# A change to a kernel

A Trainium2 kernel in raw Bass. Each change is traced through the code before it is run; then its result is given, and at the end why.

## The kernel

This version passes the check below. Parts that the changes do not touch are left out, as marked.

~~~python
from contextlib import ExitStack
import concourse.bass as bass
from concourse import mybir
F32 = mybir.dt.float32
F32R = mybir.dt.float32r
I32 = mybir.dt.int32
U32 = mybir.dt.uint32
ALU = mybir.AluOpType
ACT = mybir.ActivationFunctionType
AX = mybir.AxisListType
P = 128
NB, NPATCH, NTXT, D, F, NE = 16, 36, 32, 256, 1024, 8
SEQ = 1 + NPATCH + NTXT
T = NB * SEQ
PATCH = 768
EPS = 1e-5
KD = D // P
KF = F // P
TOK = 96
NTOK = NB * NPATCH // TOK
KP = PATCH // P
GB = 4
NG = NB // GB
GT = GB * SEQ
QSCALE = 1.0 / 16.0
NT = -(-T // P)
# ... lines 27 to 33 left out
TILES = (2 * T - NE) // P + NE
XW = D + 5
C_TOK, C_EXP, C_GATE = D, D + 1, D + 3
CAP = -(-T // P)
RING = 3
EW = 2 * KD * F
UPW = KD * F
NX = NE + 1
S_VALID, S_RANK, S_THR, S_TILE = 0, NT, NT + NE, NT + NE + CAP
S_TOK = S_TILE + TILES
S_ONE = S_TOK + NT + 1
NSMALL = S_ONE + NE
def fusion_layer(nc, patches, txt, cls_token, cls_pos, ln1_gb, tok_w, tok_bias, ln2_g, ln2_b,
                 wq, wk, wv, w_up, w_dn, router_w, c_mats, c_small, c_pe, c_rope, out):
    ctx = ExitStack()
    early = ExitStack()
    shared = ExitStack()
    def sb(name, shape, dt=F32, where=ctx, side="left"):
        return where.enter_context(nc.sbuf_tensor(name, shape, dt, side=side))
    def sem(name):
        return ctx.enter_context(nc.semaphore(name))
    img_d = nc.dram_tensor("img_tokens", [NB * NPATCH, D], F32).ap()
    h2_d = nc.dram_tensor("h_after_attention", [T, D], F32).ap()
    slots_d = nc.dram_tensor("slots", [TILES * P, XW], F32).ap()
    with ctx:
# ... lines 59 to 64 stand in the diff
        stage = sb("stage", [P, 2, UPW])
        gact = sb("gact", [P, 2, SN])
        hT_n = sb("hT_n", [P, 2, KD, TPAD], F32R, shared, "right")
        hid = sb("hid", [P, 2, KF, SN], F32R, shared, "right")
# ... lines 69 to 71 left out
        rtab = sb("rtab", [P, 4, NE])
# ... lines 73 to 75 left out
        etab = sb("etab", [P, TILES])
        ecmp = sb("ecmp", [P, TILES * NE])
        eplace = sb("eplace", [1, TILES], I32)
        ekeep = sb("ekeep", [1, 2, TILES])
        ytab = sb("ytab", [1, 2, TILES])
        additions = sb("additions", [1, TILES], I32)
        tend_int = sb("tend_int", [1, NE], I32)
        slot_i = sb("slot_i", [P, 2, NT], I32)
        rw = sb("rw", [P, KD, NE])
        lturn = sb("lturn", [NE, TPAD])
        rws = sb("rws", [P, 2, KD, NE], F32R)
        st2 = sb("st2", [P, NT, 6])
        mv2 = sb("mv2", [P, NT, 2])
        rs2 = sb("rs2", [P, NT])
        h2f = sb("h2f", [P, NBUF_FLAT, D])
        ring0_pad = early.enter_context(nc.sbuf_tensor("ring0_pad", [P, 2 * EW], F32))
        xp = sb("xp", [TOK, NTOK, PATCH], where=early)
        tw = sb("tw", [P, KP, D], where=early)
        lngb = sb("lngb", [P, 2, KP], where=early)
        xT = sb("xT", [P, 2, KP, TOK], where=early)
        tt = sb("tt", [TOK, 3, D], where=early)
        pe = sb("pe", [TOK, NTOK, D], where=early)
        vecs = sb("vecs", [TOK, 3, D], where=early)
        tst = sb("tst", [TOK, 2 * NTOK, 12], where=early)
        tmv = sb("tmv", [TOK, 2 * NTOK, 2], where=early)
        trs = sb("trs", [TOK, 2 * NTOK], where=early)
# ... lines 102 to 107 stand in the diff
        ast = sb("ast", [SEQ, NG, GB, 6], where=early)
# ... lines 109 to 115 stand in the diff
        sc = sb("sc", [SEQ, GB, SEQ], where=early)
        pr = sb("pr", [SEQ, GB, SEQ], where=early)
        asm = sb("asm", [SEQ, 3, GB], where=early)
        prT = sb("prT", [SEQ, GB, SEQ], where=early)
        vv = xp[0:SEQ, 0:3, :].rearrange("p n w -> p (n w)")[:, 0:2 * GB * D].rearrange(
            "p (u b d) -> p u b d", u=2, b=GB)
        early.close()
        ring = sb("ring", [P, RING, 2, EW], F32R)
        xg = sb("xg", [P, 2, XW])
        xgT = sb("xgT", [P, 2, 2, KD, P], F32R)
        hg = sb("hg", [P, 2, F])
        hgT = sb("hgT", [P, 2, 2, KF, P], F32R, side="right")
        gate = sb("gate", [P, TILES])
        junk = sb("junk", [P, 2, 2])
        dest = sb("dest", [P, TILES], I32)
        y_all = sb("y_all", [P, TILES, D], side="right")
        ps = ctx.enter_context(nc.psum_tensor("ps", [P, 8, 512], F32))
        patches_in = [sem(f"patches_in{i}") for i in range(NTOK)]
        tok_w_in, tok_vec_in, consts_in = sem("tok_w_in"), sem("tok_vec_in"), sem("consts_in")
# ... lines 135 to 140 stand in the diff
        cls_ready, first_in = sem("cls_ready"), sem("first_in")
        pe_in, rope_in, text_in = sem("pe_in"), sem("rope_in"), sem("text_in")
# ... lines 143 to 149 stand in the diff
        a_pv, a_h2 = sem("a_pv"), sem("a_h2")
        h2_out = [sem(f"h2_out{i}") for i in range(NG)]
        f_in = [sem(f"f_in{i}") for i in range(NBUF_FLAT)]
        f_stats, f_rstd, f_normed, f_base, f_tr, f_hi, f_lo = (
            sem(n) for n in ("f_stats", "f_rstd", "f_normed", "f_base", "f_tr", "f_hi", "f_lo"))
        pads, rws_ready, logits = sem("pads"), sem("rws_ready"), sem("logits")
        l_turned, l_taken = sem("l_turned"), sem("l_taken")
        r_sub, r_exp, r_mask, r_prefix, r_slots, r_tiles = (
            sem(n) for n in ("r_sub", "r_exp", "r_mask", "r_prefix", "r_slots", "r_tiles"))
        slot_free = sem("slot_free")
        empty_row = sem("empty_row")
        slots_init, slots_out = sem("slots_init"), sem("slots_out")
        w_in = [sem(f"w_in{i}") for i in range(2)]
        w_free, w_ready = sem("w_free"), sem("w_ready")
        s_up, s_act, s_hi, s_lo, s_down, s_base = (
            sem(n) for n in ("s_up", "s_act", "s_hi", "s_lo", "s_down", "s_base"))
        x_in = [sem(f"x_in{i}") for i in range(2)]
# ... lines 167 to 172 stand in the diff
            return [i for i in range(NT) if needs[i] == g]
        flat_bank = [2 + i % 2 if needs[i] < NG - 1 else 4 + 2 * (i % 2) for i in range(NT)]
        hidden_bank, turned_bank = 2, 0
        up_bank, down_bank = (2, 3), (0, 1, 5)
        block = ctx.enter_context(nc.Block())
        def run_steps(eng, step):
            for s in range(-1, 3):
                step(s, s % 2, first=True, x=s >= 0, tr=s >= 0)
            pairs = (TILES - 2 - 3) // 2
# ... lines 182 to 184 left out
            for s in range(3 + 2 * pairs, TILES + 1):
                step(s, s % 2, x=s + 2 < TILES, up=s + 1 < TILES, tr=s < TILES)
        @block.sync
        def _(sp):
            for i in range(NTOK):
                sp.dma_start(xp[:, i, :], patches[TOK * i:TOK * (i + 1), :]).then_inc(patches_in[i], 16)
            for n, v in enumerate((tok_bias, ln2_g, ln2_b)):
                sp.dma_start(vecs[:, n, :], v.partition_broadcast(TOK)).then_inc(tok_vec_in, 16)
            sp.dma_start(clsr[:, 0, :], cls_token).then_inc(cls_in, 16)
            sp.dma_start(clsr[:, 1, :], cls_pos).then_inc(cls_in, 16)
            sp.dma_start(pe[:, :, :], c_pe).then_inc(pe_in, 16)
            sp.dma_start(h[1 + NPATCH:SEQ, :, :], txt.rearrange("b s d -> s b d")).then_inc(text_in, 16)
            for n, w in enumerate((wq, wk)):
                sp.dma_start(wqk[:, n, :, :], w.rearrange("(k p) d -> p k d", p=P)).then_inc(attn_w_in, 16)
            sp.dma_start(wvs[:, :, :], wv.rearrange("(k p) d -> p k d", p=P)).then_inc(attn_w_in, 16)
            sp.dma_start(rope[:, :, :], c_rope).then_inc(rope_in, 16)
            sp.dma_start(small[:, :], c_small).then_inc(consts_in, 16)
            sp.dma_start(rw[:, :, :], router_w.rearrange("(k p) e -> p k e", p=P)).then_inc(router_in, 16)
            sp.wait_ge(cls_ready, 1)
            sp.dma_start(h[0:1, :, :], clsr[0:1, 2:3, :].to_broadcast([1, NB, D])).then_inc(text_in, 16)
            g = 0
            for i in range(NTOK):
                sp.wait_ge(t_done, i + 1)
                sp.dma_start(img_d[TOK * i:TOK * (i + 1), :], tt[:, i % 3, :]).then_inc(img_out[i], 16)
                while g < NG and NPATCH * GB * (g + 1) <= TOK * (i + 1):
# ... lines 210 to 216 left out
            sp.dma_start(slots_d.rearrange("(t p) w -> p t w", p=P),
                         gact[:, 0:1, 0:XW].to_broadcast([P, TILES, XW])).then_inc(slots_init, 16)
            sp.dma_start(out[T:T + P, :], gact[:, 0, 0:D]).then_inc(slots_init, 16)
            for g in range(NG):
                sp.wait_ge(a_h2, g + 1)
                sp.dma_start(h2_d[GT * g:GT * (g + 1), :].rearrange("(b s) d -> s b d", s=SEQ),
# ... lines 223 to 235 left out
            for t in range(2):
                sp.dma_start(xg[:, t, :], slots_d[P * t:P * (t + 1), :]).then_inc(x_in[t], 16)
            with sp.Fori(0, (TILES - 3) // 2) as i:
                for c in range(2):
                    sp.wait_ge(x_tr, 2 * i + (1 + c))
                    sp.wait_ge(x_meta, 2 * i + (1 + c))
                    sp.dma_start(xg[:, c, :], slots_d[bass.ds(2 * P * i + P * (2 + c), P), :]).then_inc(x_in[c], 16)
            t = TILES - 1
            sp.wait_ge(x_tr, t - 1)
            sp.wait_ge(x_meta, t - 1)
            sp.dma_start(xg[:, t % 2, :], slots_d[P * t:P * (t + 1), :]).then_inc(x_in[t % 2], 16)
            sp.wait_ge(y_out, 16 * TILES)
        @block.gpsimd
        def _(pool):
            link_count = [0]
            def link(ins):
                link_count[0] += 1
                ins.then_inc(s_pool, 1)
                pool.wait_ge(s_pool, link_count[0])
# ... lines 255 to 259 left out
            def tiles_before(x):
                return pool.value_load(tend_int[0:1, x - 1:x], min_val=0, max_val=TILES)
            def split(x, part, c0, c1):
                pool.wait_ge(w_in[part], 16 * (x + 1))
                hi, lo = (ring[:, x % RING, v, UPW * part + c0:UPW * part + c1] for v in range(2))
                link(nc.gpsimd.tensor_scalar(hi, stage[:, part, c0:c1], 1.0, 0.0, ALU.mult, ALU.add))
                return nc.gpsimd.tensor_tensor(lo, stage[:, part, c0:c1], hi.bitcast(F32), ALU.subtract)
            def turn_done(x):
                pool.wait_ge(w_free, 2 * x + 2)
                pool.sem_inc(w_ready, 4)
            def prepare_half(x, part):
                if x > RING and part == 0:
                    pool.wait_ge(ffn_done, tiles_before(x - RING) + 1)
                    pool.sem_inc(slot_free, 1)
                elif x == RING and part == 0:
                    pool.wait_ge(ffn_done, 1)
                split(x, part, 0, UPW).then_inc(w_free, 1)
                if part == 1:
# ... lines 278 to 283 stand in the diff
            def attention_root(g):
                pool.wait_ge(a_stats, g + 1)
                root(ars[:, g, :], amv[:, g, :, 1], SEQ, a_rstd)
            for k in range(NTOK + 4):
                if k < NTOK:
                    pool.wait_ge(t_stats, k + 1)
                    root(trs[:, k:k + 1], tmv[:, k, 1:2], TOK, t_rstd)
                if k == NTOK + 3:
# ... lines 292 to 304 stand in the diff
                i = k - 3
                if 0 <= i < NTOK:
# ... lines 307 to 312 stand in the diff
                    load_weights(k - 1)
            def attention_sin(g):
                if g == 0:
# ... lines 316 to 318 left out
                for n in (1, 0):
                    pool.wait_ge(a_qks, 2 * g + 2 - n)
                    last = nc.gpsimd.tensor_tensor(
                        qsin[:, n, :, :].rearrange("p w (b s) -> p (w b) s", b=GB),
                        qks[:, n, :, :].rearrange("p w (b s) -> p (w b) s", b=GB),
                        rope[:, 1:2, :].to_broadcast([P, 2 * GB, SEQ]), ALU.mult)
# ... lines 325 to 329 left out
            def flat_bases(g):
                for i in flat_tiles_after(g):
                    pool.wait_ge(f_normed, i + 1)
                    r = ROWS[i]
                    nc.gpsimd.tensor_tensor(base[0:r, i, :], h2f[0:r, i % NBUF_FLAT, :], hx[0:r, i, 0:D],
                                            ALU.add).then_inc(f_base, 1)
            def shared_piece(n):
                part = n // 2
                last = split(0, part, UPW // 2 * (n % 2), UPW // 2 * (n % 2 + 1))
                if n % 2:
                    last.then_inc(w_free, 1)
                    if n == 3:
                        turn_done(0)
                    load_weights(part + 2)
            attention_root(2)
            attention_sin(0)
            shared_piece(0)
            attention_root(3)
            for g in range(NG):
                if g + 1 < NG:
                    attention_sin(g + 1)
                if g < 3:
# ... lines 352 to 368 left out
                        slots_d, bass.IndirectOffsetOnAxis(ap=slot_i[0:ROWS[i], k, i:i + 1].bitcast(U32), axis=0),
                        hx[0:ROWS[i], i, :], None).then_inc(slots_out, 16)
            for x in range(2, NX):
# ... lines 372 to 378 stand in the diff
                    pool.sem_inc(rows_free, 1)
                pool.wait_ge(y_ready, t + 1)
                pool.indirect_dma_start(out, bass.IndirectOffsetOnAxis(ap=dest[:, t:t + 1].bitcast(U32), axis=0),
                                        y_all[:, t, :], None, compute_op=ALU.add).then_inc(y_out, 16)
        @block.scalar
        def _(act):
# ... lines 385 to 390 stand in the diff
                if i >= 2:
                    act.wait_ge(t_mm, i - 1)
                for c in range(KP):
                    last = nc.scalar.activation(xT[:, i % 2, c, :],
                                                ps[:, 2 * (i % 2) + c // 3, TOK * (c % 3):TOK * (c % 3 + 1)],
                                                ACT.Identity, bias=lngb[:, 1, c:c + 1], scale=lngb[:, 0, c:c + 1])
                last.then_inc(t_aff, 1)
            def attention_norm(g):
                act.wait_ge(a_rstd, g + 1)
                act.wait_ge(a_norm_in, g + 1)
                if g >= 1:
                    act.wait_ge(a_tr, g)
                for b in range(GB):
                    last = nc.scalar.activation(hn[:, b, :], h[:, GB * g + b, :], ACT.Identity,
                                                bias=anb[:, g, b:b + 1], scale=ars[:, g, b:b + 1])
                last.then_inc(a_normed, 1)
            def attention_copy(g):
# ... lines 408 to 414 stand in the diff
                    act.wait_ge(a_sin, 2 * g)
                    act.wait_ge(a_rope, g)
                for n in (1, 0):
                    nc.scalar.activation(qks[:, n, :, :], ps[:, 2 + 2 * n:4 + 2 * n, 0:GT], ACT.Copy).then_inc(a_qks, 1)
            def attention_values(g):
# ... lines 420 to 422 left out
                nc.scalar.activation(vv[:, g % 2, :, :].rearrange("p (a b) d -> p a (b d)", a=2),
                                     ps[0:SEQ, 6:8, :], ACT.Copy).then_inc(a_vs, 1)
            def attention_exp(g):
                act.wait_ge(a_sub, g + 1)
                if g >= 1:
                    act.wait_ge(a_pT, g)
                nc.scalar.activation(pr[:, :, :], sc[:, :, :], ACT.Exp, scale=QSCALE).then_inc(a_exp, 1)
            def flat_high(tiles):
                for i in tiles:
                    act.wait_ge(f_tr, i + 1)
                    nc.scalar.activation(hT_n[:, 0, :, P * i:P * i + ROWS[i]],
                                         ps[:, flat_bank[i], 0:KD * P].rearrange("p (k t) -> p k t", k=KD)[:, :, 0:ROWS[i]],
                                         ACT.Copy).then_inc(f_hi, 1)
            attention_norm(0)
            attention_copy(0)
            attention_norm(1)
            attention_halves(0)
            attention_values(0)
# ... lines 441 to 449 stand in the diff
                    attention_copy(g + 2)
                if g + 1 < NG:
                    flat_high(flat_tiles_after(g - 1))
# ... lines 453 to 462 left out
            def logits_copy(q):
                act.wait_ge(l_turned, q + 1)
                nc.scalar.activation(lturn[:, SN * q:SN * (q + 1)], ps[0:NE, 7, 0:SN], ACT.Copy).then_inc(l_taken, 1)
# ... lines 466 to 477 left out
            def x_high(s, c, first=False):
                act.wait_ge(x_tr, s + 3)
                if not (first and s < 0):
                    act.wait_ge(e_up, 2 * s + 2)
                nc.scalar.activation(xgT[:, c, 0, :, :], ps[:, 4, 0:KD * P].rearrange("p (k t) -> p k t", k=KD),
                                     ACT.Copy).then_inc(x_hi, 1)
            for s in (-2, -1):
                x_high(s, s % 2, first=True)
# ... lines 486 to 490 left out
            def step(s, c, first=False, x=True, up=True, tr=True):
                if x:
                    x_high(s, c, first)
                if up:
                    if not (first and s < 1):
# ... lines 496 to 500 left out
                if tr:
                    if not (first and s < 2):
                        act.wait_ge(ffn_done, s)
                    for half in range(2):
                        act.wait_ge(e_tr, 2 * s + (1 + half))
                        nc.scalar.activation(hgT[:, c, 0, 4 * half:4 * half + 4, :],
                                             ps[:, turned_bank + half, :].rearrange("p (k t) -> p k t", k=4),
                                             ACT.Copy).then_inc(e_hi, 1)
            run_steps(act, step)
        @block.tensor
        def _(te):
            def transpose(o, i, n):
                return nc.tensor.transpose(o, i, ident[0:n, 0:n])
            def ring_place(turn):
                return nc.s_assert_within(turn % 4, 0, RING - 1,
                                          skip_runtime_bounds_check_because="eplace is made of a place in the ring")
            te.wait_ge(first_in, 32)
            def tok_transposes(i):
# ... lines 519 to 521 left out
                for c in range(KP):
                    last = transpose(ps[:, 2 * (i % 2) + c // 3, TOK * (c % 3):TOK * (c % 3 + 1)],
                                     xp[:, i, P * c:P * (c + 1)], TOK)
                last.then_inc(t_tr, 1)
            def tok_product(i):
# ... lines 527 to 529 left out
                for c in range(KP):
                    last = nc.tensor.matmul(ps[0:TOK, 4 + i % 2, 0:D], xT[:, i % 2, c, :], tw[:, c, :],
                                            start=c == 0, stop=c == KP - 1)
                last.then_inc(t_mm, 1)
            tok_transposes(0)
            te.wait_ge(tok_w_in, 16)
            for i in range(NTOK):
                if i + 1 < NTOK:
                    tok_transposes(i + 1)
                tok_product(i)
# ... lines 540 to 546 stand in the diff
                    for c in range(KD):
# ... lines 548 to 574 stand in the diff
                te.wait_ge(a_vs, g + 1)
                for b in range(GB):
                    for c in range(KD):
                        last = nc.tensor.matmul(ps[0:SEQ, 7, SEQ * b:SEQ * (b + 1)], qk[:, c, 0, SEQ * b:SEQ * (b + 1)],
                                                qk[:, c, 1, SEQ * b:SEQ * (b + 1)], start=c == 0, stop=c == KD - 1)
                last.then_inc(a_scores, 1)
            def attention_probs(g):
                te.wait_ge(a_exp, g + 1)
                for b in range(GB):
                    last = transpose(ps[0:SEQ, 6, SEQ * b:SEQ * (b + 1)], pr[:, b, :], SEQ)
# ... lines 585 to 591 stand in the diff
                last.then_inc(a_pv, 1)
            def flat_transposes(tiles):
                for i in tiles:
                    te.wait_ge(f_normed, i + 1)
# ... lines 596 to 598 left out
                        te.wait_ge(a_pTs, NG)
                    if i >= 2:
                        te.wait_ge(f_lo, i - 1)
                    for c in range(KD):
# ... lines 603 to 608 stand in the diff
                    te.wait_ge(x_lo, s + 2)
                for k in range(KD):
                    last = transpose(ps[:, 4, P * k:P * (k + 1)], xg[:, c, P * k:P * (k + 1)], P)
                last.then_inc(x_tr, 1)
            def split_product(o, pairs):
                for n, (a, b) in enumerate(pairs):
                    nc.tensor.matmul(o, a[0], b[0], start=n == 0, stop=False)
                    nc.tensor.matmul(o, a[0], b[1], start=False, stop=False)
                    last = nc.tensor.matmul(o, a[1], b[0], start=False, stop=n == len(pairs) - 1)
                return last
            def router(q):
# ... lines 620 to 624 left out
                split_product(ps[0:NE, 7, 0:SN],
                              [([rws[:, v, c, :] for v in range(2)],
                                [hT_n[:, v, c, SN * q:SN * (q + 1)] for v in range(2)])
                               for c in range(KD)]).then_inc(l_turned, 1)
# ... lines 629 to 633 left out
            def shared_up(n0, n1):
                for n in range(n0, n1):
# ... lines 636 to 639 left out
                    split_product(ps[:, up_bank[n % 2], 0:SN],
                                  [([ring[:, 0, v, F * c + P * f:F * c + P * (f + 1)] for v in range(2)],
                                    [hT_n[:, v, c, SN * q:SN * (q + 1)] for v in range(2)]) for c in range(KD)]
# ... lines 643 to 704 left out
            for n in range(NSG * KF - LAG, NSG * KF):
                if n + 1 == NSG * KF:
                    te.wait_ge(r_tiles, 1)
# ... lines 708 to 712 left out
            te.sem_inc(ffn_done, 1)
            def step(s, c, first=False, x=True, up=True, tr=True):
                if x:
                    x_transposes(s, c, first)
                if up:
                    te.wait_ge(x_lo, s + 2)
# ... lines 719 to 725 left out
                    for half in range(2):
                        if not (first and s < 0):
                            te.wait_ge(e_act, 2 * s + (1 + half))
                        split_product(ps[:, hidden_bank + half, :],
                                      [([xgT[:, 1 - c, v, k, :] for v in range(2)],
                                        [w[:, v, F * k + 512 * half:F * k + 512 * (half + 1)] for v in range(2)])
                                       for k in range(KD)]).then_inc(e_up, 1)
                if tr:
                    if first and s == 0:
                        te.wait_ge(s_base, NT)
                    for half in range(2):
                        te.wait_ge(e_act, 2 * s + (1 + half))
                        if not (first and s < 1):
# ... lines 739 to 743 left out
                if not (first and s < 1):
                    te.wait_ge(e_lo, 2 * s)
                    if not (first and s < 2):
                        te.wait_ge(y_ready, s - 1)
                    turn = te.value_load(eplace[0:1, bass.ds(s - 1, 1)], min_val=4, max_val=4 * NX + RING)
                    place = ring_place(turn)
                    w = ring[:, bass.ds(place, 1), :, :].rearrange("p a v n -> p (a v) n")
                    split_product(ps[:, 5, 0:D],
# ... lines 752 to 756 left out
        def _(dve):
            v = nc.vector
            link_count = [0]
            def link(ins):
                link_count[0] += 1
                ins.then_inc(s_dve, 1)
                dve.wait_ge(s_dve, link_count[0])
            def tok_stats(i):
# ... lines 765 to 769 left out
                v.tensor_scalar(tmv[:, i, 1:2], tmv[:, i, 1:2], EPS, None, ALU.add).then_inc(t_stats, 1)
            def tok_norm(i):
                dve.wait_ge(t_rstd, i + 1)
                v.tensor_scalar(xp[:, i, :], xp[:, i, :], tmv[:, i, 0:1], trs[:, i:i + 1], ALU.subtract,
                                ALU.mult).then_inc(t_normed, 1)
            def tok_stats2(i):
                dve.wait_ge(t_mm, i + 1)
                if i == 0:
                    dve.wait_ge(tok_vec_in, 48)
                if i >= 3:
                    dve.wait_ge(img_out[i - 3], 16)
                n = NTOK + i
                link(v.tensor_tensor(tt[:, i % 3, :], ps[0:TOK, 4 + i % 2, 0:D], vecs[:, 0, :], ALU.add))
                link(v.bn_stats(tst[:, n, 0:6], tt[:, i % 3, :]))
                link(v.bn_aggr(tmv[:, n, :], tst[:, n, 0:6]))
                v.tensor_scalar(tmv[:, n, 1:2], tmv[:, n, 1:2], EPS, None, ALU.add).then_inc(t_stats2, 1)
            def tok_norm2(i):
                dve.wait_ge(t_rstd2, i + 1)
                v.tensor_scalar(tt[:, i % 3, :], tt[:, i % 3, :], tmv[:, NTOK + i, 0:1], trs[:, NTOK + i:NTOK + i + 1],
                                ALU.subtract, ALU.mult).then_inc(t_norm2, 1)
            cos = rope[:, 0:1, :].to_broadcast([P, 2 * GB, SEQ])
            def attention_front(g):
# ... lines 792 to 799 left out
                link(last)
                v.tensor_scalar(amv[:, g, :, 1], amv[:, g, :, 1], EPS, None, ALU.add).then_inc(a_stats, 1)
            def attention_bias(g):
# ... lines 803 to 808 stand in the diff
                else:
                    dve.wait_ge(a_scores, g)
                wide = lambda x: x.rearrange("p w (b s) -> p (w b) s", b=GB)
                for n in (1, 0):
# ... lines 813 to 818 stand in the diff
                v.tensor_tensor(qk[:, 1, :, :], qk[:, 1, :, :], qsin[:, 0, :, :], ALU.subtract).then_inc(a_rope, 1)
            def attention_softmax(g):
                dve.wait_ge(a_scores, g + 1)
                s3 = ps[0:SEQ, 7, 0:GT].rearrange("p (b s) -> p b s", b=GB)
                link(v.tensor_reduce(asm[:, 0, :], s3, AX.X, ALU.max))
                if g >= 1:
                    dve.wait_ge(a_exp, g)
                v.tensor_tensor(sc[:, :, :], s3, asm[:, 0, :].unsqueeze(2).to_broadcast([SEQ, GB, SEQ]),
                                ALU.subtract).then_inc(a_sub, 1)
            def attention_sums(g):
                dve.wait_ge(a_exp, g + 1)
                link(v.tensor_reduce(asm[:, 1, :], pr[:, :, :], AX.X, ALU.add))
                link(v.reciprocal(asm[:, 2, :], asm[:, 1, :]))
            def attention_probs(g):
# ... lines 833 to 835 left out
                v.tensor_copy(prT[:, :, :], ps[0:SEQ, 6, 0:GT].rearrange("p (b s) -> p b s", b=GB)).then_inc(a_pTs, 1)
            def attention_end(g):
                dve.wait_ge(a_pv, g + 1)
                for b in range(GB):
                    last = v.scalar_tensor_tensor(
                        out=h[:, GB * g + b, :], in0=ps[0:SEQ, b // 2, D * (b % 2):D * (b % 2 + 1)],
                        scalar=asm[:, 2, b:b + 1], in1=h[:, GB * g + b, :], op0=ALU.mult, op1=ALU.add)
                last.then_inc(a_h2, 1)
            def flat_stats(i):
# ... lines 845 to 848 left out
                v.tensor_scalar(mv2[0:r, i, 1:2], mv2[0:r, i, 1:2], EPS, None, ALU.add).then_inc(f_stats, 1)
            def flat_norm(i):
                r = ROWS[i]
                dve.wait_ge(f_rstd, i + 1)
                v.tensor_scalar(hx[0:r, i, 0:D], h2f[0:r, i % NBUF_FLAT, :], mv2[0:r, i, 0:1], rs2[0:r, i:i + 1], ALU.subtract,
                                ALU.mult).then_inc(f_normed, 1)
            def flat_low(tiles):
                for i in tiles:
# ... lines 857 to 859 left out
                    v.tensor_tensor(hT_n[:, 1, :, cols],
                                    ps[:, flat_bank[i], 0:KD * P].rearrange("p (k t) -> p k t", k=KD)[:, :, 0:r],
                                    hT_n[:, 0, :, cols].bitcast(F32), ALU.subtract).then_inc(f_lo, 1)
            for k in range(NTOK + 4):
                if k < NTOK:
# ... lines 865 to 876 stand in the diff
            attention_bias(1)
            dve.wait_ge(consts_in, 16)
            link(v.memset(gact[:, 0, 0:XW], 0.0))
            v.memset(gact[:, 0, C_EXP:C_EXP + 2], -1.0)
            v.tensor_copy(gact[:, 0, C_TOK:C_TOK + 1], small[:, S_TOK + NT:S_TOK + NT + 1]).then_inc(empty_row, 1)
            v.tensor_copy(hx[:, :, C_TOK], small[:, S_TOK:S_TOK + NT])
            dve.wait_ge(router_in, 16)
            link(v.tensor_copy(rws[:, 0, :, :], rw[:, :, :]))
            v.tensor_tensor(rws[:, 1, :, :], rw[:, :, :], rws[:, 0, :, :].bitcast(F32), ALU.subtract).then_inc(rws_ready, 1)
            def shared_parts(n0, n1):
                for n in range(n0, n1):
# ... lines 888 to 892 left out
                    v.tensor_tensor(hid[:, 1, f, :], gact[:, n % 2, :], hid[:, 0, f, :].bitcast(F32),
                                    ALU.subtract).then_inc(s_lo, 1)
            def shared_end(i0, i1):
                for i in range(i0, i1):
                    dve.wait_ge(s_down, KF * (i // SG + 1))
                    dve.wait_ge(f_base, i + 1)
                    r = ROWS[i]
# ... lines 900 to 905 stand in the diff
                for i in flat_tiles_after(g - 1):
                    flat_norm(i)
                if g == 0:
# ... lines 909 to 940 left out
            over_e = lambda a: a.unsqueeze(2).to_broadcast([P, NT, NE])
            rank = small[:, S_RANK:S_RANK + NE].unsqueeze(1).to_broadcast([P, NT, NE])
            dve.wait_ge(logits, 1)
            lg = n3(ps[:, 7, SN:SN + NT * NE])
            link(v.tensor_reduce(rsm[:, 0, :], lg, AX.X, ALU.max))
            v.tensor_tensor(n3(rout[:, 0, :]), lg, over_e(rsm[:, 0, :]), ALU.subtract).then_inc(r_sub, 1)
            dve.wait_ge(r_exp, 1)
            link(v.tensor_reduce(rsm[:, 1, :], n3(rout[:, 1, :]), AX.X, ALU.add))
            link(v.reciprocal(rsm[:, 2, :], rsm[:, 1, :]))
            link(v.tensor_tensor(n3(rout[:, 2, :]), n3(rout[:, 1, :]), over_e(rsm[:, 2, :]), ALU.mult))
            for k in range(2):
                pk, gk = rout[:, 2 + k, :], rsm[:, 3 + k, :]
                pick = rpick[:, k, :]
                link(v.tensor_reduce(gk, n3(pk), AX.X, ALU.max))
                link(v.tensor_tensor(n3(rout[:, 4, :]), n3(pk), over_e(gk), ALU.is_equal))
                link(v.tensor_tensor(n3(rout[:, 4, :]), n3(rout[:, 4, :]), rank, ALU.mult))
                link(v.tensor_reduce(rsm[:, 5 + k, :], n3(rout[:, 4, :]), AX.X, ALU.max))
                link(v.tensor_tensor(n3(pick), over_e(rsm[:, 5 + k, :]), rank, ALU.is_equal))
                if k == 0:
                    link(v.scalar_tensor_tensor(out=rout[:, 3, :], in0=pick, scalar=-2.0, in1=pk,
                                                op0=ALU.mult, op1=ALU.add))
            link(v.tensor_tensor(rsel[:, 0:NE * NT], rpick[:, 0, :], rpick[:, 1, :], ALU.add))
            v.memset(rsel[:, NE * NT:], 0.0)
            link(v.tensor_tensor(n3(rsel[:, 0:NE * NT]), n3(rsel[:, 0:NE * NT]),
                                 over_e(small[:, S_VALID:S_VALID + NT]), ALU.mult))
            for k in range(2):
                v.tensor_copy(hx[:, :, C_GATE + k], rsm[:, 3 + k, :])
                last = v.tensor_scalar(hx[:, :, C_EXP + k], rsm[:, 5 + k, :], -1.0, float(NE), ALU.mult, ALU.add)
# ... lines 969 to 973 left out
            link(v.tensor_copy(rtab[:, 0, :], ps[:, 6, NE * NT:NE * (NT + 1)]))
            c3 = rcmp[:, :].rearrange("p (e k) -> p e k", k=CAP)
            link(v.tensor_tensor(c3, rtab[:, 0, :].unsqueeze(2).to_broadcast([P, NE, CAP]),
                                 small[:, S_THR:S_THR + CAP].unsqueeze(1).to_broadcast([P, NE, CAP]), ALU.is_gt))
            link(v.tensor_reduce(rtab[:, 1, :], c3, AX.X, ALU.add))
            link(v.tensor_tensor_scan(rtab[:, 2, :], small[:, S_ONE:S_ONE + NE], rtab[:, 1, :], 0.0, ALU.mult, ALU.add))
            link(v.tensor_tensor(rtab[:, 3, :], rtab[:, 2, :], rtab[:, 1, :], ALU.subtract))
            link(v.tensor_scalar(rtab[:, 3, :], rtab[:, 3, :], float(P), None, ALU.mult))
            link(v.tensor_tensor(n3(rout[:, 5, :]), n3(ps[:, 6, 0:NE * NT]),
                                 rtab[:, 3, :].unsqueeze(1).to_broadcast([P, NT, NE]), ALU.add))
            for k in range(2):
                link(v.tensor_tensor(rout[:, 6 + k, :], rout[:, 5, :], rpick[:, k, :], ALU.mult))
                link(v.tensor_reduce(rsm[:, k, :], n3(rout[:, 6 + k, :]), AX.X, ALU.add))
                link(v.tensor_copy(slot_i[:, k, :], rsm[:, k, :]))
            v.tensor_copy(tend_int[:, :], rtab[0:1, 2, :]).then_inc(r_slots, 1)
            shared_parts(KF + 2, KF + 4)
            e3 = ecmp[:, :].rearrange("p (t e) -> p t e", e=NE)
            link(v.tensor_tensor(e3, small[:, S_TILE:S_TILE + TILES].unsqueeze(2).to_broadcast([P, TILES, NE]),
                                 rtab[:, 2, :].unsqueeze(1).to_broadcast([P, TILES, NE]), ALU.is_ge))
            link(v.tensor_reduce(etab[:, :], e3, AX.X, ALU.add))
            link(v.tensor_scalar(etab[:, :], etab[:, :], float(NE - 1), None, ALU.min))
            link(v.tensor_scalar(ekeep[:, 0, :], etab[0:1, :], float(RING - 1), float(-RING), ALU.is_ge, ALU.mult))
# ... lines 996 to 1009 stand in the diff
                dve.wait_ge(x_in[c], 8 * s + (32 - 8 * c))
                et = etab[:, bass.ds(s + 2, 1)]
                if not (first and s < 0):
                    dve.wait_ge(x_meta, s + 1)
                v.scalar_tensor_tensor(out=junk[:, c, :], in0=xg[:, c, C_EXP:C_EXP + 2], scalar=et,
                                       in1=xg[:, c, C_GATE:C_GATE + 2], op0=ALU.is_equal, op1=ALU.mult,
                                       accum_out=gate[:, bass.ds(s + 2, 1)])
                v.tensor_copy(dest[:, bass.ds(s + 2, 1)], xg[:, c, C_TOK:C_TOK + 1]).then_inc(x_meta, 1)
                dve.wait_ge(x_hi, s + 3)
                v.tensor_tensor(xgT[:, c, 1, :, :], ps[:, 4, 0:KD * P].rearrange("p (k t) -> p k t", k=KD),
                                xgT[:, c, 0, :, :].bitcast(F32), ALU.subtract).then_inc(x_lo, 1)
            shared_parts(2 * KF + 2, 3 * KF)
# ... lines 1022 to 1027 stand in the diff
                if tr:
                    for half in range(2):
                        dve.wait_ge(e_hi, 2 * s + (1 + half))
                        v.tensor_tensor(hgT[:, c, 1, 4 * half:4 * half + 4, :],
                                        ps[:, turned_bank + half, :].rearrange("p (k t) -> p k t", k=4),
                                        hgT[:, c, 0, 4 * half:4 * half + 4, :].bitcast(F32),
                                        ALU.subtract).then_inc(e_lo, 1)
                if not (first and s < 1):
                    dve.wait_ge(ffn_done, s + 1)
                    dve.wait_ge(x_meta, s)
                    v.tensor_scalar(y_all[:, bass.ds(s - 1, 1), :].rearrange("p a d -> p (a d)"), ps[:, 5, 0:D],
                                    gate[:, bass.ds(s - 1, 1)], None, ALU.mult).then_inc(y_ready, 1)
            run_steps(dve, step)
def kernel(**inputs):
# ... lines 1042 to 1046 left out
    side, ps = 6, 16
# ... lines 1048 to 1056 left out
    small = np.concatenate([tok[:, :NT] < T, row(NE - np.arange(NE)), row(P * np.arange(CAP)), row(np.arange(TILES)),
# ... lines 1058 to 1062 left out
    pe = pe[np.arange(NB * NPATCH) % NPATCH].reshape(NTOK, TOK, D).transpose(1, 0, 2)
    theta = np.power(f32(10000.0), (f32(-2.0) * (np.arange(D // 2, dtype=f32) - f32(1.0)) / f32(D)).astype(f32)).astype(f32)
    angle = theta[:, None] * np.arange(SEQ, dtype=f32)[None, :]
    rope = np.stack([np.cos(angle), np.sin(angle)], 1).astype(f32)
    arrays = {
        "patches": patches, "txt": a["txt"], "cls_token": a["tok_cls_token"].reshape(1, D),
        "cls_pos": a["tok_cls_pos_embedding"].reshape(1, D), "ln1_gb": np.stack([a["tok_ln1_g"], a["tok_ln1_b"]]).reshape(2, KP, P).transpose(2, 0, 1),
        "tok_w": a["tok_W"], "tok_bias": a["tok_bias"], "ln2_g": a["tok_ln2_g"], "ln2_b": a["tok_ln2_b"],
        "wq": a["attn_wq"][halves].T, "wk": a["attn_wk"][halves].T, "wv": a["attn_wv"].T,
        "w_up": up.reshape(NX, KD, P, F).transpose(0, 2, 1, 3).reshape(NX, P, UPW),
        "w_dn": down.reshape(NX, KF, P, D).transpose(0, 2, 1, 3).reshape(NX, P, UPW),
        "router_w": a["ffn_router_w"], "c_mats": mats, "c_small": small, "c_pe": pe, "c_rope": rope,
# ... lines 1075 to 1083 left out
    return r.results[0]["out_tokens"][:T].reshape(NB, SEQ, D)
~~~

## The check

Each version is built for the chip and then run in the instruction-level simulator with its race detector on. The run must end, and the outputs must be finite and agree with the reference within bounds. A version can fail by a data race, a semaphore race, a deadlock, NaN or inf, wrong values, a read of memory that it has not written, or a refusal by the build. The simulator fills memory that was never written with NaN and refuses most reads of bytes that still belong to an earlier tile.

## Change 1, to the kernel above

~~~diff
--- before.py
+++ after.py
@@ -59,6 +59,7 @@
         mats = sb("mats", [P, 3, P])
         ident, upper, ones = mats[:, 0, :], mats[:, 1, :], mats[:, 2, :]
         small = sb("small", [P, NSMALL])
+        warm = sb("warm", [P, 1])
         half_neg = sb("half_neg", [P, NT])
         hx = sb("hx", [P, NT, XW])
         base = sb("base", [P, NT, D])
@@ -102,6 +103,8 @@
         clsr = sb("clsr", [1, 3, D], where=early)
         wqk = sb("wqk", [P, 2, KD, D], where=early)
         wvs = sb("wvs", [P, KD, D], where=early)
+        wqk2 = sb("wqk2", [P, 2, 2, KD, D], F32R, where=early)
+        wv2 = sb("wv2", [P, 2, KD, D], F32R, where=early)
         rope = sb("rope", [P, 2, SEQ], where=early)
         h = sb("h", [SEQ, NB, D], where=early)
         hn = sb("hn", [SEQ, GB, D], where=early)
@@ -109,7 +112,7 @@
         amv = sb("amv", [SEQ, NG, GB, 2], where=early)
         ars = sb("ars", [SEQ, NG, GB], where=early)
         anb = sb("anb", [SEQ, NG, GB], where=early)
-        hT = sb("hT", [P, 2, KD, GT], where=early)
+        hT = sb("hT", [P, 2, 2, KD, GT], F32R, where=early)
         qks = sb("qks", [P, 2, 2, GT], where=early)
         qsin = sb("qsin", [P, 2, 2, GT], where=early)
         qk = sb("qk", [P, 2, 2, GT], where=early)
@@ -135,6 +138,7 @@
         attn_w_in, cls_in, router_in = sem("attn_w_in"), sem("cls_in"), sem("router_in")
         s_dve = sem("dve_chain")
         s_pool = sem("pool_chain")
+        half_ready = sem("half_ready")
         t_stats, t_rstd = sem("t_stats"), sem("t_rstd")
         t_normed, t_tr, t_aff, t_norm2 = sem("t_normed"), sem("t_tr"), sem("t_aff"), sem("t_norm2")
         t_mm, t_stats2, t_rstd2, t_done = sem("t_mm"), sem("t_stats2"), sem("t_rstd2"), sem("t_done")
@@ -143,7 +147,7 @@
         img_out = [sem(f"img_out{i}") for i in range(NTOK)]
         h_in = [sem(f"h_in{i}") for i in range(NG)]
         a_stats, a_rstd, a_normed, a_tr, a_hT = (sem(n) for n in ("a_stats", "a_rstd", "a_normed", "a_tr", "a_hT"))
-        a_norm_in = sem("a_norm_in")
+        a_norm_in, a_low, a_w = sem("a_norm_in"), sem("a_low"), sem("a_w")
         a_qks, a_sin = sem("a_qks"), sem("a_sin")
         a_qk, a_rope, a_v, a_vs = (sem(n) for n in ("a_qk", "a_rope", "a_v", "a_vs"))
         a_scores, a_sub, a_exp, a_pT, a_pTs = (sem(n) for n in ("a_scores", "a_sub", "a_exp", "a_pT", "a_pTs"))
@@ -167,6 +171,7 @@
         x_tr, x_meta, x_hi, x_lo = sem("x_tr"), sem("x_meta"), sem("x_hi"), sem("x_lo")
         e_up, e_act, e_tr, e_hi, e_lo = (sem(n) for n in ("e_up", "e_act", "e_tr", "e_hi", "e_lo"))
         ffn_done, y_ready, y_out = sem("ffn_done"), sem("y_ready"), sem("y_out")
+        r_additions = sem("r_additions")
         base_out, rows_free = sem("base_out"), sem("rows_free")
         needs = [-(-(P * i + ROWS[i]) // GT) for i in range(NT)]
         def flat_tiles_after(g):
@@ -278,6 +283,7 @@
                     turn_done(x)
                 load_weights(2 * x + part + 2)
             link(nc.gpsimd.memset(half_neg[:, :], -0.5))
+            pool.sem_inc(half_ready, 1)
             nc.gpsimd.memset(hT_n[:, :, :, T:TPAD].bitcast(F32), 0.0).then_inc(pads, 1)
             def root(o, i, n, done):
                 nc.gpsimd.tensor_tensor(o, i, half_neg[0:n, 0:o.shape[-1]], ALU.pow).then_inc(done, 1)
@@ -292,13 +298,9 @@
                     attention_root(1)
                 i = k - 4
                 if 0 <= i < NTOK:
-                    if i == 0:
-                        pool.wait_ge(tok_vec_in, 48)
-                        pool.wait_ge(pe_in, 16)
                     pool.wait_ge(t_norm2, i + 1)
                     o = tt[:, i % 3, :]
                     link(nc.gpsimd.tensor_tensor(o, o, vecs[:, 1, :], ALU.mult))
-                    link(nc.gpsimd.tensor_tensor(o, o, vecs[:, 2, :], ALU.add))
                     nc.gpsimd.tensor_tensor(o, o, pe[:, i, :], ALU.add).then_inc(t_done, 1)
                 if k == NTOK + 1:
                     attention_root(0)
@@ -307,6 +309,10 @@
                     pool.wait_ge(t_stats2, i + 1)
                     root(trs[:, NTOK + i:NTOK + i + 1], tmv[:, NTOK + i, 1:2], TOK, t_rstd2)
                 if k == 3:
+                    pool.wait_ge(tok_vec_in, 48)
+                    pool.wait_ge(pe_in, 16)
+                    link(nc.gpsimd.tensor_tensor(pe[:, :, :], pe[:, :, :],
+                                                 vecs[:, 2:3, :].to_broadcast([TOK, NTOK, D]), ALU.add))
                     pool.wait_ge(cls_in, 32)
                     nc.gpsimd.tensor_tensor(clsr[:, 2, :], clsr[:, 0, :], clsr[:, 1, :], ALU.add).then_inc(cls_ready, 1)
                 if k in (1, 2):
@@ -372,7 +378,7 @@
                 for part in range(2):
                     prepare_half(x, part)
             pool.wait_ge(base_out, 16 * (NSG + 1))
-            pool.wait_ge(r_tiles, 1)
+            pool.wait_ge(r_additions, 1)
             for t in range(TILES):
                 if t >= 1:
                     pool.wait_ge(y_out, pool.value_load(additions[0:1, t:t + 1], min_val=16, max_val=16 * TILES))
@@ -385,6 +391,8 @@
             act.dma_start(mats[:, :, :], c_mats).then_inc(first_in, 16)
             act.dma_start(lngb[:, :, :], ln1_gb).then_inc(first_in, 16)
             act.dma_start(tw[:, :, :], tok_w.rearrange("(k p) d -> p k d", p=P)).then_inc(tok_w_in, 16)
+            act.wait_ge(half_ready, 1)
+            nc.scalar.activation(warm[:, :], half_neg[:, 0:1], ACT.Identity)
             act.wait_ge(first_in, 32)
             for i in range(NTOK):
                 act.wait_ge(t_tr, i + 1)
@@ -408,7 +416,7 @@
                 act.wait_ge(a_tr, g + 1)
                 if g >= 2:
                     act.wait_ge(a_v, g - 1)
-                nc.scalar.activation(hT[:, g % 2, :, :], ps[:, 0:2, 0:GT], ACT.Copy).then_inc(a_hT, 1)
+                nc.scalar.activation(hT[:, g % 2, 0, :, :], ps[:, 0:2, 0:GT], ACT.Copy).then_inc(a_hT, 1)
             def attention_halves(g):
                 act.wait_ge(a_qk, g + 1)
                 if g >= 1:
@@ -441,9 +449,9 @@
             attention_copy(1)
             attention_norm(2)
             for g in range(NG):
+                attention_exp(g)
                 if g == NG - 1:
                     flat_high(flat_tiles_after(g - 1))
-                attention_exp(g)
                 if g + 1 < NG:
                     attention_halves(g + 1)
                 if g + 2 < NG:
@@ -540,7 +548,7 @@
             def attention_transposes(g):
                 te.wait_ge(a_normed, g + 1)
                 if g >= 1:
-                    te.wait_ge(a_hT, g)
+                    te.wait_ge(a_low, g)
                 if g >= 3:
                     te.wait_ge(a_h2, g - 2)
                 for b in range(GB):
@@ -548,27 +556,26 @@
                         last = transpose(ps[:, c, SEQ * b:SEQ * (b + 1)], hn[:, b, P * c:P * (c + 1)], SEQ)
                 last.then_inc(a_tr, 1)
             def attention_qk(g):
-                te.wait_ge(a_hT, g + 1)
+                te.wait_ge(a_low, g + 1)
                 if g == 0:
-                    te.wait_ge(attn_w_in, 48)
+                    te.wait_ge(a_w, 1)
                     te.wait_ge(t_stats2, NTOK)
                 else:
                     te.wait_ge(a_qks, 2 * g)
                 for eo in (1, 0):
                     for w in range(2):
-                        for c in range(KD):
-                            last = nc.tensor.matmul(ps[:, 2 + 2 * eo + w, 0:GT], wqk[:, w, c, P * eo:P * (eo + 1)],
-                                                    hT[:, g % 2, c, :], start=c == 0, stop=c == KD - 1)
+                        last = split_product(ps[:, 2 + 2 * eo + w, 0:GT],
+                                             [([wqk2[:, v, w, c, P * eo:P * (eo + 1)] for v in range(2)],
+                                               [hT[:, g % 2, v, c, :] for v in range(2)]) for c in range(KD)])
                 last.then_inc(a_qk, 1)
             def attention_v(g):
                 if g >= 1:
                     te.wait_ge(a_sub, g)
                     te.wait_ge(a_pTs, g)
                 for b in (2, 3, 0, 1):
-                    for c in range(KD):
-                        last = nc.tensor.matmul(ps[0:SEQ, 6 + b // 2, D * (b % 2):D * (b % 2 + 1)],
-                                                hT[:, g % 2, c, SEQ * b:SEQ * (b + 1)], wvs[:, c, :],
-                                                start=c == 0, stop=c == KD - 1)
+                    last = split_product(ps[0:SEQ, 6 + b // 2, D * (b % 2):D * (b % 2 + 1)],
+                                         [([hT[:, g % 2, v, c, SEQ * b:SEQ * (b + 1)] for v in range(2)],
+                                           [wv2[:, v, c, :] for v in range(2)]) for c in range(KD)])
                 last.then_inc(a_v, 1)
             def attention_scores(g):
                 te.wait_ge(a_rope, g + 1)
@@ -585,7 +592,7 @@
                 last.then_inc(a_pT, 1)
             def attention_out(g):
                 te.wait_ge(a_pTs, g + 1)
-                te.wait_ge(a_hT, min(g + 3, NG))
+                te.wait_ge(a_low, min(g + 3, NG))
                 for b in range(GB):
                     last = nc.tensor.matmul(ps[0:SEQ, b // 2, D * (b % 2):D * (b % 2 + 1)], prT[:, b, :],
                                             vv[:, g % 2, b, :], start=True, stop=True)
@@ -603,6 +610,13 @@
                         last = transpose(ps[:, flat_bank[i], P * c:P * c + ROWS[i]],
                                          hx[0:ROWS[i], i, P * c:P * (c + 1)], ROWS[i])
                     last.then_inc(f_tr, 1)
+            def x_transposes(s, c, first=False):
+                te.wait_ge(x_in[c], 8 * s + (32 - 8 * c))
+                if not (first and s < -1):
+                    te.wait_ge(x_lo, s + 2)
+                for k in range(KD):
+                    last = transpose(ps[:, 4, P * k:P * (k + 1)], xg[:, c, P * k:P * (k + 1)], P)
+                last.then_inc(x_tr, 1)
             def x_transposes(s, c, first=False):
                 te.wait_ge(x_in[c], 8 * s + (32 - 8 * c))
                 if not (first and s < -1):
@@ -803,6 +817,17 @@
                 dve.wait_ge(a_rstd, g + 1)
                 v.scalar_tensor_tensor(out=anb[:, g, :], in0=amv[:, g, :, 0], scalar=-1.0, in1=ars[:, g, :],
                                        op0=ALU.mult, op1=ALU.mult).then_inc(a_norm_in, 1)
+            def attention_low(g):
+                dve.wait_ge(a_hT, g + 1)
+                v.tensor_tensor(hT[:, g % 2, 1, :, :], ps[:, 0:2, 0:GT], hT[:, g % 2, 0, :, :].bitcast(F32),
+                                ALU.subtract).then_inc(a_low, 1)
+            def attention_weights():
+                dve.wait_ge(attn_w_in, 48)
+                v.tensor_copy(wqk2[:, 0, :, :, :], wqk[:, :, :, :])
+                link(v.tensor_copy(wv2[:, 0, :, :], wvs[:, :, :]))
+                v.tensor_tensor(wqk2[:, 1, :, :, :], wqk[:, :, :, :], wqk2[:, 0, :, :, :].bitcast(F32), ALU.subtract)
+                v.tensor_tensor(wv2[:, 1, :, :], wvs[:, :, :], wv2[:, 0, :, :].bitcast(F32),
+                                ALU.subtract).then_inc(a_w, 1)
             def attention_rope(g):
                 if g == 0:
                     dve.wait_ge(rope_in, 16)
@@ -813,6 +838,8 @@
                     dve.wait_ge(a_qks, 2 * g + 2 - n)
                     last = v.tensor_tensor(wide(qk[:, n, :, :]), wide(qks[:, n, :, :]), cos, ALU.mult)
                 link(last)
+                if 1 <= g < NG - 1:
+                    attention_low(g + 1)
                 dve.wait_ge(a_sin, 2 * g + 1)
                 link(v.tensor_tensor(qk[:, 0, :, :], qk[:, 0, :, :], qsin[:, 1, :, :], ALU.add))
                 dve.wait_ge(a_sin, 2 * g + 2)
@@ -865,12 +892,16 @@
                     tok_stats(k)
                 if 0 <= k - 1 < NTOK:
                     tok_norm(k - 1)
+                if k == NTOK + 3:
+                    attention_low(0)
                 if 0 <= k - 4 < NTOK:
                     tok_norm2(k - 4)
                 if k == NTOK + 1:
                     attention_front(0)
                 if 0 <= k - 3 < NTOK:
                     tok_stats2(k - 3)
+                if k == NTOK:
+                    attention_weights()
                 if k == NTOK + 1:
                     attention_bias(0)
             attention_front(1)
@@ -900,6 +931,7 @@
                     v.tensor_tensor(base[0:r, i, :], base[0:r, i, :], ps[0:r, down_bank[i % SG], 0:D], ALU.add).then_inc(s_base, 1)
             attention_front(2)
             attention_rope(0)
+            attention_low(1)
             attention_bias(2)
             for g in range(NG):
                 attention_softmax(g)
@@ -996,14 +1028,7 @@
             link(v.tensor_scalar(ekeep[:, 1, :], etab[0:1, :], float(2 * RING - 1), float(-RING), ALU.is_ge, ALU.mult))
             link(v.tensor_tensor(ekeep[:, 0, :], ekeep[:, 0, :], ekeep[:, 1, :], ALU.add))
             link(v.tensor_scalar(ekeep[:, 1, :], etab[0:1, :], 5.0, 5.0, ALU.mult, ALU.add))
-            link(v.tensor_tensor(eplace[:, :], ekeep[:, 0, :], ekeep[:, 1, :], ALU.add))
-            tile_no = small[0:1, S_TILE:S_TILE + TILES]
-            link(v.tensor_tensor(e3[0:1], e3[0:1], rtab[0:1, 2, :].unsqueeze(1).to_broadcast([1, TILES, NE]), ALU.mult))
-            link(v.tensor_reduce(ytab[:, 0, :], e3[0:1], AX.X, ALU.max))
-            link(v.scalar_tensor_tensor(out=ytab[:, 1, :], in0=tile_no, scalar=rtab[0:1, 2, NE - 1:NE], in1=tile_no,
-                                        op0=ALU.is_ge, op1=ALU.mult))
-            link(v.tensor_tensor(ytab[:, 0, :], ytab[:, 0, :], ytab[:, 1, :], ALU.max))
-            v.tensor_scalar(additions[:, :], ytab[:, 0, :], 1.0, 16.0, ALU.max, ALU.mult).then_inc(r_tiles, 1)
+            v.tensor_tensor(eplace[:, :], ekeep[:, 0, :], ekeep[:, 1, :], ALU.add).then_inc(r_tiles, 1)
             shared_parts(KF + 4, 2 * KF + 2)
             shared_end(SG, 2 * SG)
             def x_low(s, c, first=False):
@@ -1022,6 +1047,13 @@
             for s in (-2, -1):
                 x_low(s, s % 2, first=True)
             shared_end(2 * SG, NT)
+            tile_no = small[0:1, S_TILE:S_TILE + TILES]
+            link(v.tensor_tensor(e3[0:1], e3[0:1], rtab[0:1, 2, :].unsqueeze(1).to_broadcast([1, TILES, NE]), ALU.mult))
+            link(v.tensor_reduce(ytab[:, 0, :], e3[0:1], AX.X, ALU.max))
+            link(v.scalar_tensor_tensor(out=ytab[:, 1, :], in0=tile_no, scalar=rtab[0:1, 2, NE - 1:NE], in1=tile_no,
+                                        op0=ALU.is_ge, op1=ALU.mult))
+            link(v.tensor_tensor(ytab[:, 0, :], ytab[:, 0, :], ytab[:, 1, :], ALU.max))
+            v.tensor_scalar(additions[:, :], ytab[:, 0, :], 1.0, 16.0, ALU.max, ALU.mult).then_inc(r_additions, 1)
             def step(s, c, first=False, x=True, up=True, tr=True):
                 if x:
                     x_low(s, c, first)
~~~

### Trace

1. Hunks in order.
- `warm` [P,1], kept for the whole kernel.
- `wqk2` and `wv2` (F32R), in `early`.
- `hT` doubled to [P,2,2,KD,GT], F32R.
- Semaphores `half_ready`, `a_low`, `a_w`, `r_additions`.
- Pool increments `half_ready`; the `ln2_b` add moves into `pe` at k == 3.
- Pool's last loop waits on `r_additions`.
- Scalar gets a warming activation; `attention_copy` writes half 0 of `hT`; `attention_exp` moves ahead of `flat_high` in the last trip.
- Tensor waits on `a_low`/`a_w` and uses `split_product` for q, k, v (banks 2-7); `x_transposes` is defined twice.
- Vector gets `attention_low` (banks 0, 1) and `attention_weights`; the `additions` table moves after `shared_end(2 * SG, NT)`.

2. `warm`. `half_neg` is written by a memset under `link`, which waits for completion before `pool.sem_inc(half_ready, 1)`. Scalar waits for 1 before reading, and `warm` has no reader. Closed.

3. `pe`. At k == 3 Pool waits `tok_vec_in` 48 and `pe_in` 16, all from DMAs that SP issues before its `cls_ready` wait. The add is linked, and the first reads of `pe` and `vecs[:, 1, :]` come at k == 4. The result o*g + (pe + b) is the same sum. Closed.

4. `attention_weights`. Three DMAs raise `attn_w_in` to 48. Two copies run, and only the second is linked. Does the subtract read `wqk2[:, 0]` too early? The Trainium skill's PSUM page states that VectorE's queue is strict FIFO, and the link waits for the second copy, behind the first. `a_w` on the last subtract covers the earlier one likewise. Closed.

5. Does `attention_low(0)` at k == 9 (NTOK = 6) wait in a cycle? It needs `a_hT` 1, so `a_tr` 1, `a_normed` 1, then `a_rstd` 1 (Pool, k == 7) and `a_norm_in` 1 (Vector, k == 7). Group 0's image rows need only `t_done` 2. Nothing in these waits needs `tok_norm2(5)`. Pool's `attention_root(1)` at k == 9 waits for `attention_front(1)`, which needs nothing from that Pool trip. No cycle.

6. Later lows. `attention_low(1)` follows `attention_rope(0)`; low(2) and low(3) sit in rope(1) and rope(2), giving `a_low` 4. low(2) needs scalar's `attention_copy(2)`, directly behind `attention_halves(1)`, whose outputs rope(1) has already awaited. `attention_out(1)` waits for `a_low` 4, so rope(2) must precede `attention_end(1)` on Vector; that order is in left-out lines.

7. Banks 0 and 1. The low read follows the ACT copy by `a_hT`. `attention_transposes(g)` waits `a_low` g, and `attention_out(g)` waits `a_low` min(g + 3, 4). The `hT` slot is guarded by `a_v` g - 1 before the copy. No bank conflict.

8. Products. `hT` halves have shape [P, KD, 276], matching `ps[:, 0:2, 0:GT]`; Vector reads one PSUM and one SBUF operand. Each `split_product` finishes before the next group starts in its bank. The second `x_transposes` is identical. The Trainium skill does not say that 69 stationary columns are illegal for float32r.

9. `attention_exp(3)` before `flat_high`. needs = 1,1,2,2,3,3,4,4,4, so trip 3 takes tiles 2 and 3. Their `flat_norm` comes after `attention_softmax(3)` on Vector, so exp(3) cannot depend on them. No deadlock.

10. `r_additions`. Pool waits for it before `additions`; `eplace` stays under `r_tiles`. `e3` is still unchanged between, since the printed lines do not write `ecmp` again. Closed.

11. Memory. `early` is a left stack, while `hT_n` and `hid` come from the right under `shared`. Is `shared` closed before `early` opens? Later left data plus both right sets would need about 167508 + 43008 + 41984 = 252500 bytes, above about 208 KiB. So `shared` must close before `hgT`, and the lines from `early.close()` to `y_all` are printed without such a close. It therefore lies in left-out lines before `early`, and the allocator does not keep `early` clear of `hT_n`.

12. Right side: `hT_n` is 2*2*1152*4 = 18432 bytes, at about 194560..212992. `hid` is 24576 bytes, at about 169984..194560.

13. Permanent left bytes. `mats` 1536, `small` 276, `warm` 4, `half_neg` 36, `hx` 9396, `base` 9216, `stage` 16384 and `gact` 3072 give 39920. Router buffers, sized from their uses (rout 2304, rsm 252, rpick 576, rsel 320, rtab 128, rcmp 288), bring 43788. From `etab` to `rs2` is 6728, giving 50516. `h2f` adds 1024 per buffer; NBUF_FLAT is left out.

14. Early bytes. `ring0_pad` is 32768. Then `xp` to `trs` is 42240, `clsr` 3072, `wqk` 4096, `wvs` 2048, `wqk2` 8192, `wv2` 4096, `rope` 552, `h` 16384, `hn` 4096, the four small ones 640, `hT` 8832, `qks`, `qsin`, `qk` 13248, `sc` and `pr` 2208, `asm` 48 and `prT` 1104: 110856. The end is 50516 + 32768 + 110856 = 194140, plus 1024 per `h2f` buffer. One buffer gives 195164, two 196188, four 198236. Every case passes 194560. Before the change the end was 16708 lower (181528 with four), inside `hid` but below `hT_n`.

15. Is that overlap live? With four buffers the offsets inside `hT_n` are: `qk` tail below 316, `sc` 316..1420, `pr` 1420..2524, `asm` to 2572, `prT` 2572..3676. That is half 0, k 0, columns up to 919. `flat_high` writes columns 0..255 in trip 2 (tiles 0, 1) and 256..511, bytes 1024..2047, in trip 3.

16. Trip 3: scalar runs exp(3), which writes `pr`, then `flat_high` on tile 2 after `act.wait_ge(f_tr, i + 1)`. In the printed lines, Vector's `attention_sums(3)` and tensor's transposes of `pr[:, b, :]` wait only `a_exp` 4. No printed wait makes `flat_high` wait for `a_pT` 4 or the sums. With two buffers `prT` lies at 524..1628, and trip 2's writes of bytes 0..1023 meet `prT`, whose readers are in `attention_out`; the scalar queue has no wait on `a_pv` there. Trip 2's `flat_high` also lands on bytes of `sc`/`qk` (four buffers) that group 3 then rewrites, damaging `hT_n`.

17. Did the passing version carry this? Its tail overlapped `hid`, written only by the shared expert, not by `flat_high`. The growth by `wqk2`, `wv2` and the doubled `hT` moves the tail into `hT_n`. Ring slot 1 still faces `xp` to the start of `pe`, unchanged. The late set ends near 209500, so it fits.

18. Weighing. Synchronisation of the new halves closes; the order of rope(2) and end(1) is unseen. The strongest fault is the overlap of live attention buffers with `hT_n`, with unordered accesses from scalar against tensor and Vector. The race detector should report it before the resulting wrong values are compared. The remaining doubt is the exact start of the right-hand side and the left-out sizes. Forecast: a data race.

Verdict before the run: it fails with a data race (chance of passing: 27 in 100).

### Result

The version failed with a data race.

~~~text
RaceCondition: Single-core race (core 0)
WRITE(hT_n) without proper synchronization with prior op READ(pr) which is DVE instruction #155, but this WRITE is only synchronized with DVE instructions through #154.
Prior Instruction I-4192 : DVE TensorReduce wait:S[a_exp]>=3 out=[dt.float32@asm_set+4:[[12, 69], [1, 4]]] in=[dt.float32@pr_set:[[276, 69], [69, 4], [1, 69]]] op=AluOpType.add axis=AxisListType.X  update:S[dve_chain]++1
Current Instruction I-1065 : ACT Activation wait:S[f_tr]>=2 out=[dt.float32r@hT_n_set+128:[[4608, 128], [1152, 2], [1, 128]]] in=[dt.float32@ps_set+1536:[[4096, 128], [1, 256]], 0, 1, 0] func=ActivationFunctionType.Copy  update:S[f_hi]++1
~~~

## Trying a fix

Steps 11 to 16 found this overlap: `hT_n_set+128` is tile 1 from `flat_high` in trip 2, against `pr` read in `attention_sums(2)` (`a_exp` 3). The tail passes the start of `hT_n` by under about 3300 bytes; `qks` in dead `xT` returns 4416.

~~~diff
--- before.py
+++ after.py
@@ -114,5 +114,6 @@
         anb = sb("anb", [SEQ, NG, GB], where=early)
         hT = sb("hT", [P, 2, 2, KD, GT], F32R, where=early)
-        qks = sb("qks", [P, 2, 2, GT], where=early)
+        qks = xT[:, :, :, :].rearrange("p u k t -> p (u k t)")[:, 0:4 * GT].rearrange(
+            "p (n w t) -> p n w t", n=2, w=2)
         qsin = sb("qsin", [P, 2, 2, GT], where=early)
         qk = sb("qk", [P, 2, 2, GT], where=early)
~~~

`xT` holds 1152 floats and `qks` needs 1104. The first write to `qks` waits for `a_qk`, behind every `tok_product` on TensorE, so `xT` is dead. The early tail then ends below `hT_n`. `qks` now lies under ring slot 1, whose refill likely waits for the last use of `vv`, later than every read of `qks`. The unseen first writes of `hid`, which more buffers now overlap, are the main doubt. Chance of passing: 77 in 100.

The patched version passed the check.

The patched version passed, though it was not run on a chip. The patch cures the fault: `qks` reuses `xT`, so the 4416 bytes come off the tail without a new wait or any part of the change lost; `qks` gives up space of its own. The refill wait behind `vv` was a guess at left-out lines. Another place for the space, untried and resting on the same guess, is `xp[0:SEQ, 3:6, :]`, unused by `vv`, for `sc`, `pr` and `prT`.

## Why change 1 failed

The rule is the message's: two accesses to the same bytes, at least one of them a write, need an order between them, even when the code gives the buffers different names. In the passing kernel, distance likely protected these lines: the tail ended lower, inside `hid`.

A chip would likely be harmed (not run): the Trainium skill's architecture overview calls unsynced concurrent access to the same memory a real hazard, and an early write would corrupt the softmax sums. A wait before the sums alone would not make the sharing safe: `attention_exp(3)` writes `pr` after that `flat_high` in the scalar queue, over bytes of tile 1 in `hT_n`.

The trace in hindsight. The forecast was right, and steps 14 to 16 decided it. Step 16 worked out `pr` against trip 3, while the message shows trip 2 and tile 1. By the trace's sums, its cases of one, two and four `h2f` buffers put no byte of `pr` under tile 1; three buffers, left out, put part of `pr` there. Steps 11 to 14 rest on left-out router shapes and NBUF_FLAT, and step 11 infers where `shared` closes. The failing run settles that `pr` and `hT_n` overlap. The pass of the patched version settles the order that step 6 left open: `attention_out(1)` waits for `a_low` 4, which rope(2) supplies, so with end(1) ahead of rope(2) on Vector the run would have deadlocked.

To carry over. When tensors are added to a scope whose addresses another scope also uses, add up the bytes of both, and for each newly shared byte range find what orders the last use of the one buffer before the first write of the other.
